# A change to a kernel

A Trainium2 kernel in raw Bass. Each change is traced through the code before it is run; then its result is given, and at the end why.

## The inputs

From the reference program:

~~~python
kernel_name = 'mk_decoder_preln_d1_seqx_r4_3f988f'
~~~

The reference program's inputs, by name, type and shape:

~~~text
x: float32 [4, 512, 512]
ctx_1024: float32 [4, 512, 256]
L0_attn_Wq: float32 [512, 512]
L0_attn_Wk: float32 [512, 512]
L0_attn_Wv: float32 [512, 512]
L0_attn_Wo: float32 [512, 512]
L0_xattn_Wq: float32 [128, 256]
L0_xattn_bq: float32 [128]
L0_xattn_Wk: float32 [128, 256]
L0_xattn_bk: float32 [128]
L0_ffn_gate_W_packed: int32 [4096, 256]
L0_ffn_gate_scales: float32 [4096, 16]
L0_ffn_up_W_packed: int32 [4096, 256]
L0_ffn_up_scales: float32 [4096, 16]
L0_ffn_down_W_packed: int32 [512, 2048]
L0_ffn_down_scales: float32 [512, 128]
~~~

## The kernel

This version passes the check below. Parts that the changes do not touch are left out, as marked.

~~~python
from contextlib import ExitStack
import numpy as np
import concourse.bass as bass
from concourse import mybir
F32 = mybir.dt.float32
F16 = mybir.dt.float16
I32 = mybir.dt.int32
U32 = mybir.dt.uint32
I16 = mybir.dt.int16
U8 = mybir.dt.uint8
ALU = mybir.AluOpType
ACT = mybir.ActivationFunctionType
AX = mybir.AxisListType
RMAX = bass.bass_isa.ReduceOp.max
P = 128
B, T, D = 4, 512, 512
HEADS, DH = 16, 32
C, DX = 256, 128
F = 4096
QBLOCK = 32
TT = T // P
KT = D // P
HG = HEADS // 4
UNITS = HG * TT
NB = F // 256
HALF = 768
EPS = 1e-5
XS = 2.0 ** 11
QS = 2.0 ** -18
# ... lines 30 to 36 left out
class Steps:
    def __init__(self, eng, sem, base, per):
        self.eng, self.sem, self.base, self.per, self.k = eng, sem, base, per, 0
    def mark(self, ins):
        ins.then_inc(self.sem, 1)
        self.k += 1
    def settle(self):
        self.eng.wait_ge(self.sem, self.base + self.k)
    def end(self):
        assert self.k == self.per, (self.k, self.per)
def decoder_layer(nc, x, ctx_1024, Wq, Wk, Wv, Wo, xWq, xbq, xWk, xbk, gate_p, gate_s, up_p, up_s, down_p, down_s, out):
    with ExitStack() as ctx:
        def sem(name):
            return ctx.enter_context(nc.semaphore(name))
        def psum(name, shape, dt):
            return ctx.enter_context(nc.psum_tensor(name, shape, dt))
        def keep(name, shape, dt):
# ... lines 54 to 59 stand in the diff
        fac = keep("fac", [P, 7], F32)
        ifac = keep("ifac", [P, 7], F32)
        col = keep("col", [P, 12], F32)
        C_EXP, C_NEXP, C_O, C_G, C_I, C_OUT, C_SG, C_SU, C_SD = (col[:, i:i + 1] for i in range(9))
        tmpc = keep("tmpc", [P, 4], F32)
        first = ExitStack()
        def sb(name, shape, dt):
            return first.enter_context(nc.sbuf_tensor(name, shape, dt))
        stack = sb("stack", [P, 2, HEADS, T], F16)
        w_raw = stack[:].rearrange("p a h t -> p (a h t)").bitcast(F32).rearrange("p (w k n) -> p w k n", w=4, k=KT)
        w_split = sb("w_split", [P, 2, 4, KT, D], F16)
        xn = sb("xn", [P, TT, D], F32)
        xt = sb("xt", [P, 2, KT, T], F16)
        qk = sb("qk", [P, 4, 2, T], F16)
        V = sb("V", [P, TT, D], F32)
        v_tail = sb("v_tail", [P, 2, D], F32)
        prob = sb("prob", [P, 2, 4, T], F32)
        prob_t = sb("prob_t", [P, 2, 4, T], F32)
        o_t = sb("o_t", [P, 2, HG, T], F16)
        att_t = sb("att_t", [P, 2, KT, T], F16)
        c_in = sb("c_in", [P, TT, C], F32)
        c_t = prob_t[:, 0, 0:2, :]
        qk_x = prob_t[:, 1, 0:2, :]
        e_p = prob[:, 0, :, :]
# ... lines 84 to 89 stand in the diff
        ones = V[:].rearrange("p t d -> p (t d)")[:, 0:5 * P]
        o_raw = o_t[:].rearrange("p a h t -> p (a h t)").bitcast(F32)
        gs_in = o_raw[:, 0:1024].rearrange("p (i n k) -> p i n k", i=2, k=D // QBLOCK)
        ds_in = o_raw[:, 1024:1536].rearrange("p (t k) -> p t k", t=KT)
        gu_st = [prob[0:16].rearrange("p a j t -> p (a j t)"), prob_t[0:16].rearrange("p a j t -> p (a j t)")]
        d_st = v_tail[:, 0]
        most = sb("most", [P, 7], F32)
        most_all = sb("most_all", [P, 7], F32)
        expo = sb("expo", [P, 2, 7], I32)
        pk_in = sb("pk_in", [P, 6, C], I32)
        pk_16 = sb("pk_16", [P, 6, C], F16)
        pk_t = sb("pk_t", [P, 2, HALF], I16)
        st6 = sb("st6", [P, TT, 6], F32)
        mv = sb("mv", [P, TT, 2], F32)
        var = sb("var", [P, TT], F32)
        rs = sb("rs", [P, 2, TT], F32)
# ... lines 106 to 113 stand in the diff
        first.close()
        second = ExitStack()
        def sb2(name, shape, dt):
            return second.enter_context(nc.sbuf_tensor(name, shape, dt))
        ring = sb2("ring", [P, 2, 8, 2, HALF], F16)
        xf = sb2("xf", [P, 2, 2, KT, T], F16)
        pk_in2 = sb2("pk_in2", [P, 2, HALF], I16)
        sc_in = sb2("sc_in", [P, 2, HALF], F32)
        bits = sb2("bits", [P, 2, HALF // 2], U32)
        codes = sb2("codes", [P, 2, HALF // 2], U32)
        w_full = sb2("w_full", [P, 2, HALF], F32)
        g_sb = sb2("g_sb", [P, 2, T], F32)
# ... lines 126 to 132 left out
        ld_w, ld_s, ld_x0, ld_x, ld_small = (sem(n) for n in ("ld_w", "ld_s", "ld_x0", "ld_x", "ld_small"))
        ld_ctx, ld_pk = sem("ld_ctx"), sem("ld_pk")
        const_ones, const_done = sem("const_ones"), sem("const_done")
        most_done, all_done, fac_step = sem("most_done"), sem("all_done"), sem("fac_step")
        w_hi, w_lo = sem("w_hi"), sem("w_lo")
        st_full, st_out, st_stored = sem("st_full"), sem("st_out"), sem("st_stored")
        xw_full, xw_done = sem("xw_full"), sem("xw_done")
        ln_step = [sem(f"ln{i}_step") for i in range(3)]
        ln_done = [sem(f"ln{i}_done") for i in range(3)]
        spread_full = [sem(f"spread{i}_full") for i in range(3)]
        spread_hi = [sem(f"spread{i}_hi") for i in range(3)]
        spread_lo = [sem(f"spread{i}_lo") for i in range(3)]
# ... lines 145 to 152 stand in the diff
            sem(n) for n in ("en_full", "en_max", "en_exp", "en_step", "att_full", "att_hi", "att_lo"))
        pk_conv, pk_full, pk_out0, pk_out1, pk_stored = (sem(n) for n in ("pk_conv", "pk_full", "pk_out0", "pk_out1", "pk_stored"))
        xf_stored = sem("xf_stored")
        in_pk, in_xf = [sem("in_pk0"), sem("in_pk1")], [sem("in_xf0"), sem("in_xf1")]
        dq_step, dq_full, dq_hi, dq_lo = (sem(n) for n in ("dq_step", "dq_full", "dq_hi", "dq_lo"))
        g_full, u_full, g_out, sq_out, cube_out, th_out = (sem(n) for n in ("g_full", "u_full", "g_out", "sq_out", "cube_out", "th_out"))
        gel_out, int_out, hid_hi, hid_lo, down_done, acc_full, acc_out = (
# ... lines 160 to 167 stand in the diff
            eng.sem_inc(passed, 1)
        def walk(body):
            def run(eng):
                with eng.Fori(0, B - 1) as n:
                    body(n, False)
                body(B - 1, True)
            return run
# ... lines 175 to 180 stand in the diff
            for i, src in enumerate((gate_s, up_s)):
                sp.dma_start(gs_in[:, i].rearrange("p (n r) k -> p n (r k)", r=2),
                             src.rearrange("(n p r) k -> p n (r k)", p=P, r=2)).then_inc(ld_s, 16)
            sp.dma_start(ds_in[:], down_s.rearrange("(t p) k -> p t k", p=P)).then_inc(ld_s, 16)
            for i, (w, bv) in enumerate(((xWq, xbq), (xWk, xbk))):
                sp.dma_start(xw[:, i], w).then_inc(ld_small, 16)
                sp.dma_start(xb[:, i:i + 1], bv.rearrange("(p a) -> p a", a=1)).then_inc(ld_small, 16)
            for b in range(1, B):
                sp.dma_start(X[:, b * TT:(b + 1) * TT, :], x[b].rearrange("(t p) d -> p t d", p=P)).then_inc(ld_x, 16)
            def load_ctx(n):
                if not isinstance(n, int) or n > 0:
                    sp.wait_ge(ct_full, n * 2)
# ... lines 193 to 206 stand in the diff
                for kk in range(2):
                    hb, piece = (0, kk) if i == 0 else (kk, 2 * (1 - kk))
                    dst = scale_t.rearrange("(n a) k c -> k n a c", a=2)[:, :, hb, 256 * piece:256 * piece + 256]
                    sp.dma_start(dst, gu_st[i][8 * kk:8 * kk + 8, :].rearrange("k (n c) -> k n c", n=NB)).then_inc(st_stored, 16)
            sp.wait_ge(st_out, 17)
# ... lines 212 to 241 stand in the diff
                sp.dma_start(pk_in2[:, slot], packed_t[bass.ds(hb, 1)].rearrange("a p c -> p (a c)")).then_inc(in_pk[ready], 16)
                rows = scale_t[bass.ds(hb, 1)]
                sp.dma_start(sc_in[:, slot], bass.AP(rows.tensor, rows.offset, [[HALF, 8], [0, 16], [1, HALF]])).then_inc(in_pk[ready], 16)
            def load_xf(b, slot, ready):
                sp.dma_start(xf[:, slot].rearrange("p a k t -> p (a k t)"),
                             xf_dram[bass.ds(b, 1)].rearrange("a p c -> p (a c)")).then_inc(in_xf[ready], 16)
            load_xf(0, 0, 0)
            for hb in range(4):
                if hb >= 2:
                    sp.wait_ge(dq_full, hb - 1)
                load_half(hb, hb % 2, hb % 2)
            def mlp_loads(i2, odd, dequant, nxt):
# ... lines 254 to 274 left out
            sp.wait_ge(out_stored, 16 * B)
        @block.gpsimd
        def _(pool):
            nc.gpsimd.memset(ones[:], 1.0).then_inc(const_ones, 1)
            pool.wait_ge(const_ones, 1)
            nc.gpsimd.affine_select(out=mask[:], in_=ones[:], compare_op=ALU.is_ge, fill=0.0, base=3 * P,
                                    pattern=[[-1, 5 * P]], channel_multiplier=1).then_inc(const_done, 1)
            nc.gpsimd.affine_select(out=ident[:], in_=ones[:, 0:P], compare_op=ALU.is_equal, fill=0.0, base=0,
# ... lines 283 to 288 stand in the diff
                pool.wait_ge(v_out, n * TT + TT)
                nc.gpsimd.tensor_tensor(v_tail[:, 1], V[:, 2], V[:, 3], ALU.add).then_inc(vt_step, 1)
                pool.wait_ge(vt_step, n * 2 + 1)
                nc.gpsimd.tensor_tensor(v_tail[:, 0], v_tail[:, 1], V[:, 1], ALU.add).then_inc(vt_step, 1)
# ... lines 293 to 307 stand in the diff
            def three(o, lhs, rhs, first, stop):
                pe.matmul(o, lhs(0), rhs(0), start=first, stop=False)
                pe.matmul(o, lhs(0), rhs(1), start=False, stop=False)
                return pe.matmul(o, lhs(1), rhs(0), start=False, stop=stop)
            def spread(st, n, banks):
                for k in range(KT):
                    for t in range(TT):
                        if st < 2:
                            src = xn[:, t, P * k:P * k + P]
                        else:
                            src = xn[:, t, 256 * (k // 2) + k % 2:256 * (k // 2) + 256:2]
                        mm = pe.transpose(bank[banks + k][:, P * t:P * t + P], src, ident[:])
                    mm.then_inc(spread_full[st], 1)
            def qkv(n):
                pe.wait_ge(spread_lo[0], n * KT + KT)
                for g in range(12):
                    bk = bank[g % 4]
                    if g >= 4:
                        pe.wait_ge(qk_lo, n * 8 + min(g - 3, 8))
                    for k in range(KT):
                        if g < 8:
                            w, c = g % 2, g // 2
                            mm = three(bk[:], lambda a: w_split[:, a, w, k, P * c:P * c + P], lambda a: xt[:, a, k, :], k == 0, k == KT - 1)
                        else:
# ... lines 332 to 381 stand in the diff
                    mm.then_inc(wo_full, 1)
            def mix(n):
                pe.wait_ge(spread_lo[1], n * KT + KT)
                pe.wait_ge(att_lo, n * KT + KT)
                for t in range(TT):
                    for k in range(KT):
                        mm = three(bank[t][:], lambda a: xt[:, a, k, P * t:P * t + P], lambda a: att_t[:, a, k, :], k == 0, k == KT - 1)
                    mm.then_inc(mix_full, 1)
            def context(n):
                pe.wait_ge(ld_ctx, n * 16 + 16)
                for cc in range(2):
                    for t in range(TT):
                        mm = pe.transpose(bank[4 + cc][:, P * t:P * t + P], c_in[:, t, P * cc:P * cc + P], ident[:])
                    mm.then_inc(ct_full, 1)
                pe.wait_ge(ct_done, n * 2 + 2)
                for i in range(2):
                    for cc in range(2):
                        mm = pe.matmul(bank[6 + i][:], xw_t[:, cc, i, :], c_t[:, cc, :], start=(cc == 0), stop=(cc == 1))
                    mm.then_inc(qkx_full, 1)
# ... lines 401 to 403 left out
                pe.wait_ge(en_step, n * 5 + 5)
                for k in range(KT):
# ... lines 406 to 427 stand in the diff
                    if i > 0:
                        pe.wait_ge(st_out, q + 1)
                    for e in range(4):
                        mm = pe.transpose(bank[q][0:16, P * e:P * e + P], gs_in[:, i, 4 * q + e, :], ident[:])
                    mm.then_inc(st_full, 1)
            pe.wait_ge(st_out, 9)
            for t in range(KT):
                mm = pe.transpose(bank[0][:, P * t:P * t + P], ds_in[:, t, :], ident[:])
            mm.then_inc(st_full, 1)
            pe.wait_ge(ld_small, 64)
            pe.wait_ge(st_out, 10)
            for cc in range(2):
                for i in range(2):
                    mm = pe.transpose(bank[1][:, 256 * cc + P * i:256 * cc + P * i + P], xw[:, i, P * cc:P * cc + P], ident[:])
            mm.then_inc(xw_full, 1)
# ... lines 443 to 447 left out
            qkv(0)
            pe.wait_ge(v_out, TT)
# ... lines 450 to 466 stand in the diff
                    qkv(n + 1)
                    pe.wait_ge(v_out, (n + 2) * TT)
# ... lines 469 to 471 left out
                if not last:
                    pe.wait_ge(x2_done, n * TT + TT)
                    context(n + 1)
                    pe.wait_ge(en_exp, (n + 2) * TT)
# ... lines 476 to 486 stand in the diff
                g4 = 4 * ((it // 4) % 2)
                nbl, r = s // 2, s % 2
# ... lines 489 to 492 left out
                for which in range(2):
                    done = (g_full, u_full)[which]
                    bk = bank[2 * (s % 2) + which]
                    if not (isinstance(it, int) and it == 0 and s < 2):
                        pe.wait_ge((sq_out, int_out)[which], 4 * it + s - 1)
                    for k in range(KT):
# ... lines 499 to 508 left out
                        mm = three(bk[:], w, lambda a: xf[:, par, a, k, :], k == 0, k == KT - 1)
                    mm.then_inc(done, 1)
            def down(it, par, s):
# ... lines 512 to 521 left out
                for t in range(TT):
                    mm = three(bank[4 + t][:], lambda a: hid[:, s % 2, a, P * t:P * t + P], w, s == 0, s == 3)
# ... lines 524 to 540 left out
        def _(act):
            def spread_heads(st, n, banks):
                for k in range(KT):
                    act.wait_ge(spread_full[st], n * KT + k + 1)
                    nc.scalar.activation(xt[:, 0, k, :], bank[banks + k][:], ACT.Copy, scale=XS).then_inc(spread_hi[st], 1)
            def qkv_heads(n):
                for g in range(12):
# ... lines 548 to 575 stand in the diff
                    nc.scalar.copy(c_t[:, cc, :], bank[4 + cc][:]).then_inc(ct_done, 1)
                for i in range(2):
                    act.wait_ge(qkx_full, n * 2 + i + 1)
                    nc.scalar.activation(qk_x[:, i, :], bank[6 + i][:], ACT.Identity, bias=xb[:, i:i + 1]).then_inc(qkx_done, 1)
                for m in range(TT):
                    act.wait_ge(en_max, n * TT + m + 1)
                    nc.scalar.activation(e_p[:, m, :], bank[m][:], ACT.Exp, bias=x_nm[:, m:m + 1],
                                         accum_out=x_den[:, m:m + 1]).then_inc(en_exp, 1)
                for k in range(KT):
                    act.wait_ge(att_full, n * KT + k + 1)
                    nc.scalar.copy(att_t[:, 0, k, :], bank[4 + k][:]).then_inc(att_hi, 1)
# ... lines 587 to 590 left out
            for i in range(2):
                for q in range(8):
                    act.wait_ge(st_full, 8 * i + q + 1)
                    nc.scalar.activation(gu_st[i][:, 512 * q:512 * q + 512], bank[q][0:16, :], ACT.Copy,
                                         scale=(C_SG, C_SU)[i][0:16]).then_inc(st_out, 1)
# ... lines 596 to 598 left out
            nc.scalar.copy(xw_t[:].rearrange("p a b c -> p (a b c)"), bank[1][:]).then_inc(xw_done, 1)
# ... lines 600 to 602 left out
            act.wait_ge(st_stored, 16 * (4 + NB))
            context(0)
            def body(n, last):
# ... lines 606 to 608 left out
                    exp(n, 0, j)
                for u in range(UNITS):
# ... lines 611 to 639 stand in the diff
                nc.scalar.copy(ring[:, 0, slot] if isinstance(slot, int) else ring[:, 0, bass.ds(slot, 1)].rearrange("p a b c -> p (a b) c"),
                               w_full[:]).then_inc(dq_hi, 1)
            def gate(it, s):
                q = s % 2
                step = 4 * it + s
                early = isinstance(it, int) and it == 0 and s < 2
# ... lines 646 to 648 left out
                nc.scalar.activation(g_sb[:, q], bank[2 * q][:], ACT.Copy, scale=C_G).then_inc(g_out, 1)
                if not early:
                    act.wait_ge(cube_out, step - 1)
                nc.scalar.activation(sq[:, q], bank[2 * q][:], ACT.Square, scale=C_G).then_inc(sq_out, 1)
                act.wait_ge(cube_out, step + 1)
                nc.scalar.activation(th[:, q], cube[:, q], ACT.Tanh, scale=GELU_A * GELU_B).then_inc(th_out, 1)
                act.wait_ge(int_out, step + 1)
                if not early:
                    act.wait_ge(down_done, step - 1)
                nc.scalar.copy(hid[:, q, 0], inter[:, q]).then_inc(hid_hi, 1)
            def iteration(it, deq, nxt):
                for s in range(4):
                    if s < 3:
                        gate(it, s + 1)
# ... lines 663 to 670 stand in the diff
            gate(0, 0)
            iteration(0, True, True)
# ... lines 673 to 678 left out
        def _(dve):
            def norm(st, n):
                steps = Steps(dve, ln_step[st], n * LN_STEPS, LN_STEPS)
                tile = lambda t: X[:, t, :] if isinstance(t, int) else X[:, bass.ds(t, 1), :].rearrange("p a d -> p (a d)")
# ... lines 683 to 705 left out
            def spread_tails(st, n, banks):
                for k in range(KT):
                    dve.wait_ge(spread_hi[st], n * KT + k + 1)
                    nc.vector.scalar_tensor_tensor(xt[:, 1, k, :], bank[banks + k][:], XS, xt[:, 0, k, :],
                                                   ALU.mult, ALU.subtract).then_inc(spread_lo[st], 1)
            def qkv_tails(n):
                for g in range(8):
                    dve.wait_ge(qk_hi, n * 8 + g + 1)
                    nc.vector.scalar_tensor_tensor(qk[:, g % 4, 1, :], bank[g % 4][:], QS, qk[:, g % 4, 0, :],
# ... lines 715 to 753 stand in the diff
                    at = n * TT + t
                    xv = X[:, at, :] if isinstance(at, int) else X[:, bass.ds(at, 1), :].rearrange("p a d -> p (a d)")
                    nc.vector.scalar_tensor_tensor(xv, bank[banks + t][:], factor, xv, ALU.mult, ALU.add).then_inc(done, 1)
                alone(dve, done, n * TT + TT)
            def context(n):
# ... lines 759 to 762 left out
                nc.vector.reciprocal(x_rden[:], x_den[:]).then_inc(en_step, 1)
                dve.wait_ge(en_step, n * 5 + 1)
                for m in range(TT):
                    nc.vector.tensor_scalar(e_p[:, m, :], e_p[:, m, :], x_rden[:, m:m + 1], AS, ALU.mult, ALU.mult).then_inc(en_step, 1)
# ... lines 767 to 812 left out
            steps.mark(nc.vector.tensor_tensor(C_OUT, tmpc[:, 0:1], r(SD), ALU.mult))
            steps.settle()
            steps.end()
            for w in range(4):
                dve.wait_ge(w_hi, w + 1)
                nc.vector.scalar_tensor_tensor(w_split[:, 1, w], w_raw[:, w], fac[:, w:w + 1], w_split[:, 0, w],
                                               ALU.mult, ALU.subtract).then_inc(w_lo, 1)
            spread_tails(0, 0, 0)
            dve.wait_ge(w_lo, 4)
# ... lines 822 to 828 stand in the diff
                    norm(0, n + 1)
                for j in range(4):
                    row_max(n, 0, j)
                    if j > 0:
                        shift(n, 0, j - 1)
# ... lines 834 to 861 stand in the diff
                residual(n, wo_full, 4, C_O, x1_done)
                norm(1, n)
                if not last:
                    qkv_tails(n + 1)
                spread_tails(1, n, 4)
                residual(n, mix_full, 0, 1.0 / (XS * AS), x2_done)
                norm(2, n)
# ... lines 869 to 882 stand in the diff
                dve.wait_ge(in_pk[par], 32 * (hb // 2) + 32)
                words = pk_in2[:, par].bitcast(U32)
# ... lines 885 to 969 left out
~~~

## The check

Each version is built for the chip and then run in the instruction-level simulator with its race detector on. The run must end, and the outputs must be finite and agree with the reference within bounds. A version can fail by a data race, a semaphore race, a deadlock, NaN or inf, wrong values, a read of memory that it has not written, or a refusal by the build. The simulator fills memory that was never written with NaN and refuses most reads of bytes that still belong to an earlier tile. The race detector takes semaphore waits and drains, with what follows from them, as order. Queue order serves between TensorE's matmuls and transposes, except in the row-tile case below; on another engine it does not order a compute instruction's write after an earlier compute instruction's read, whatever the distance. It also counts as data races, when nothing orders them, two engines on one PSUM bank and 32-partition quadrant, reads included; two matmuls from different row tiles of one tiling mode into one bank and quadrant; and two Pool instructions in which different Q7 cores both read or both write the same 16 partitions, the cores being counted from each operand's start partition. A wait on an engine's compute instruction covers its earlier compute instructions. Most reads of SBUF or PSUM bytes last written under another tensor's name are refused, padding included.

## Change 1, to the kernel above

~~~diff
--- before.py
+++ after.py
@@ -54,6 +54,7 @@
             return ctx.enter_context(nc.sbuf_tensor(name, shape, dt))
         packed_t = nc.dram_tensor("packed_t", (2 * NB, P, HALF), I16, kind="Internal").ap()
         scale_t = nc.dram_tensor("scale_t", (2 * NB, 8, HALF), F32, kind="Internal").ap()
+        qk_dram = nc.dram_tensor("qk_dram", (2, 2, D, T), F16, kind="Internal").ap()
         xf_dram = nc.dram_tensor("xf_dram", (B, P, 2 * KT * T), F16, kind="Internal").ap()
         bank = [psum(f"bank{i}", [P, 512], F32) for i in range(8)]
         X = keep("X", [P, B * TT, D], F32)
@@ -84,6 +85,9 @@
         xw = sb("xw", [P, 2, C], F32)
         xw_t = sb("xw_t", [P, 2, 2, DX], F32)
         xb = sb("xb", [P, 2], F32)
+        o_sum = sb("o_sum", [P, T], F32)
+        r_den = sb("r_den", [P, 2, P], F32)
+        counts = sb("counts", [P, 3, 32], F32)
         mask = sb("mask", [P, 5 * P], F32)
         ident = sb("ident", [P, P], F32)
         ident16 = sb("ident16", [P, P], F16)
@@ -106,8 +110,6 @@
         rsi = sb("rsi", [P, TT], I32)
         mx = sb("mx", [P, 2, 4], F32)
         nmx = sb("nmx", [P, 2, 4], F32)
-        den = sb("den", [P, 2, 4], F32)
-        rden = sb("rden", [P, 2, 4], F32)
         x_nm = sb("x_nm", [P, 4], F32)
         x_den = sb("x_den", [P, 4], F32)
         x_rden = sb("x_rden", [P, 4], F32)
@@ -145,8 +147,8 @@
         qkv_full, qk_hi, qk_lo, v_out, vt_step = (sem(n) for n in ("qkv_full", "qk_hi", "qk_lo", "v_out", "vt_step"))
         stacked = [sem(f"stacked{i}") for i in range(4)]
         s_full, max_done, shift_done, exp_done = (sem(n) for n in ("s_full", "max_done", "shift_done", "exp_done"))
-        den_step, norm_done, t_full = sem("den_step"), sem("norm_done"), sem("t_full")
-        pt_act, pt_dve, av_done, o_hi, o_lo = (sem(n) for n in ("pt_act", "pt_dve", "av_done", "o_hi", "o_lo"))
+        qk_in, t_full = [sem(f"qk_in{i}") for i in range(4)], sem("t_full")
+        pt_act, pt_dve, av_done, o_step, o_hi, o_lo = (sem(n) for n in ("pt_act", "pt_dve", "av_done", "o_step", "o_hi", "o_lo"))
         wo_full, x1_done, mix_full, x2_done = (sem(n) for n in ("wo_full", "x1_done", "mix_full", "x2_done"))
         ct_full, ct_done, qkx_full, qkx_done = (sem(n) for n in ("ct_full", "ct_done", "qkx_full", "qkx_done"))
         en_full, en_max, en_exp, en_step, att_full, att_hi, att_lo = (
@@ -160,8 +162,7 @@
             sem(n) for n in ("gel_out", "int_out", "hid_hi", "hid_lo", "down_done", "acc_full", "acc_out"))
         out_stored, passed = sem("out_stored"), sem("passed")
         LN_STEPS = 4 + 4 + 3 + 9
-        DEN_STEPS = {0: 2, 1: 2, 2: 1, 3: 1}
-        UNIT_DEN = [sum(DEN_STEPS[v % TT] for v in range(u)) for u in range(UNITS + 1)]
+        ROWS = 4 * UNITS
         wide = [min(T, (i + 2) * P) for i in range(TT)]
         def alone(eng, sem, value):
             eng.wait_ge(sem, value)
@@ -175,6 +176,7 @@
         block = ctx.enter_context(nc.Block())
         @block.sync
         def _(sp):
+            sp.sem_inc(xf_stored, 16)
             sp.dma_start(X[:, 0:TT, :], x[0].rearrange("(t p) d -> p t d", p=P)).then_inc(ld_x0, 16)
             for w, src in enumerate((Wq, Wk, Wv, Wo)):
                 sp.dma_start(w_raw[:, w], src.rearrange("(k p) n -> p k n", p=P)).then_inc(ld_w, 16)
@@ -193,14 +195,20 @@
                 sp.dma_start(c_in[:], ctx_1024[n].rearrange("(t p) c -> p t c", p=P) if isinstance(n, int)
                              else ctx_1024[bass.ds(n, 1)].rearrange("a (t p) c -> p (a t) c", p=P)).then_inc(ld_ctx, 16)
             def stack_heads(n):
+                def fetch(g):
+                    c, which = g // 2, g % 2
+                    sp.wait_ge(qk_in[g % 4], n * 32 + 16 * (g // 4) + 16)
+                    for part in range(4):
+                        hl = part % 2 if which == 0 else part // 2
+                        sp.dma_start(stack[32 * part:32 * part + 32, which, 4 * c:4 * c + 4, :],
+                                     qk_dram[which, hl, P * c:P * c + P, :].rearrange("(j d) t -> d j t", d=DH)).then_inc(stacked[g % 4], 16)
                 for g in range(2 * HG):
                     c, which = g // 2, g % 2
                     sp.wait_ge(qk_lo, n * 2 * HG + g + 1)
-                    for j in range(4):
-                        for part in range(4):
-                            hl = part % 2 if which == 0 else part // 2
-                            sp.dma_start(stack[32 * part:32 * part + 32, which, 4 * c + j, :],
-                                         qk[32 * j:32 * j + 32, g % 4, hl, :]).then_inc(stacked[g % 4], 16)
+                    sp.dma_start(qk_dram[which, :, P * c:P * c + P, :].rearrange("a p t -> p a t"), qk[:, g % 4]).then_inc(qk_in[g % 4], 16)
+                    if g > 0:
+                        fetch(g - 1)
+                fetch(2 * HG - 1)
             load_ctx(0)
             for i in range(2):
                 sp.wait_ge(st_out, 8 * (i + 1))
@@ -212,30 +220,34 @@
             for nb in range(NB):
                 sp.dma_start(scale_t[2 * nb + 1, :, 256:768], d_st[8 * nb:8 * nb + 8, :]).then_inc(st_stored, 16)
             stack_heads(0)
+            def load_packed(nb):
+                for i, src in enumerate((gate_p, up_p)):
+                    rows = src.rearrange("(n p r) w -> n p r w", p=P, r=2)
+                    sp.dma_start(pk_in[:, 2 * i:2 * i + 2, :], rows[bass.ds(nb, 1)].rearrange("a p r w -> p (a r) w")).then_inc(ld_pk, 16)
+                cols = down_p.rearrange("(t p) (n w) -> n p t w", p=P, w=P)
+                sp.dma_start(pk_in[:, 4:6, :].rearrange("p a (b w) -> p (a b) w", w=P),
+                             cols[bass.ds(nb, 1)].rearrange("a p t w -> p (a t) w")).then_inc(ld_pk, 16)
             def body(n, last):
-                if not last:
-                    load_ctx(n + 1)
-                    stack_heads(n + 1)
+                first_nb = n * (NB // B)
+                load_packed(first_nb)
                 for r in range(NB // B):
-                    nb = n * (NB // B) + r
-                    if r > 0 or not isinstance(n, int) or n > 0:
-                        pass
-                    sp.wait_ge(pk_conv, nb)
-                    for i, src in enumerate((gate_p, up_p)):
-                        rows = src.rearrange("(n p r) w -> n p r w", p=P, r=2)
-                        sp.dma_start(pk_in[:, 2 * i:2 * i + 2, :], rows[bass.ds(nb, 1)].rearrange("a p r w -> p (a r) w")).then_inc(ld_pk, 16)
-                    cols = down_p.rearrange("(t p) (n w) -> n p t w", p=P, w=P)
-                    sp.dma_start(pk_in[:, 4:6, :].rearrange("p a (b w) -> p (a b) w", w=P),
-                                 cols[bass.ds(nb, 1)].rearrange("a p t w -> p (a t) w")).then_inc(ld_pk, 16)
+                    nb = first_nb + r
+                    if r + 1 < NB // B:
+                        sp.wait_ge(pk_conv, nb + 1)
+                        load_packed(nb + 1)
                     sp.wait_ge(pk_out0, nb + 1)
                     sp.dma_start(packed_t[bass.ds(2 * nb, 1)].rearrange("a p c -> p (a c)"), pk_t[:, 0]).then_inc(pk_stored, 16)
                     sp.wait_ge(pk_out1, nb + 1)
                     sp.dma_start(packed_t[bass.ds(2 * nb + 1, 1)].rearrange("a p c -> p (a c)"), pk_t[:, 1]).then_inc(pk_stored, 16)
+                sp.wait_ge(pk_stored, 32 * (first_nb + NB // B))
+                if not last:
+                    load_ctx(n + 1)
+                    stack_heads(n + 1)
                 sp.wait_ge(spread_lo[2], (n + 1) * KT)
                 sp.dma_start(xf_dram[bass.ds(n, 1)].rearrange("a p c -> p (a c)"),
                              xt[:].rearrange("p a k t -> p (a k t)")).then_inc(xf_stored, 16)
             walk(body)(sp)
-            sp.wait_ge(xf_stored, 16 * B)
+            sp.wait_ge(xf_stored, 16 * B + 16)
             sp.wait_ge(pk_stored, 16 * 2 * NB)
             sp.wait_ge(st_stored, 16 * (4 + NB))
             def load_half(hb, slot, ready):
@@ -283,6 +295,8 @@
                                     pattern=[[-1, P]], channel_multiplier=1).then_inc(const_done, 1)
             nc.gpsimd.affine_select(out=ident16[:], in_=ones[:, 0:P], compare_op=ALU.is_equal, fill=0.0, base=0,
                                     pattern=[[-1, P]], channel_multiplier=1).then_inc(const_done, 1)
+            for i in range(3):
+                nc.gpsimd.memset(counts[:, i, :], 1.0 + i).then_inc(const_done, 1)
             pool.wait_ge(most_done, 7)
             nc.gpsimd.partition_all_reduce(most_all[:], most[:], P, RMAX).then_inc(all_done, 1)
             def value_sums(n):
@@ -293,15 +307,16 @@
             pool.wait_ge(st_stored, 16 * (4 + NB))
             value_sums(0)
             def body(n, last):
-                if not last:
-                    value_sums(n + 1)
                 for r in range(NB // B):
                     nb = n * (NB // B) + r
-                    pool.wait_ge(ld_pk, (nb + 1) * 48)
-                    alone(pool, pk_full, 2 * nb)
+                    if r > 0:
+                        pool.wait_ge(pk_full, 2 * nb)
+                    alone(pool, ld_pk, (nb + 1) * 48)
                     nc.gpsimd.tensor_copy(pk_16[:].rearrange("p a w -> p (a w)"),
                                           pk_in[:].rearrange("p a w -> p (a w)").bitcast(U8)
                                           .rearrange("p (c four) -> p c four", four=4)[:, :, 0]).then_inc(pk_conv, 1)
+                if not last:
+                    value_sums(n + 1)
             walk(body)(pool)
         @block.tensor
         def _(pe):
@@ -332,50 +347,55 @@
                             s = g - 8
                             mm = three(bk[:], lambda a: xt[:, a, k, P * s:P * s + P], lambda a: w_split[:, a, 2, k, :], k == 0, k == KT - 1)
                     mm.then_inc(qkv_full, 1)
-            def scores(n, u):
+            def scores(n, u, j):
                 hg, i = u // TT, u % TT
-                if i == 0:
+                if i == 0 and j == 0:
                     for g in (2 * hg, 2 * hg + 1):
-                        pe.wait_ge(stacked[g % 4], n * 512 + 256 * (g // 4) + 256)
-                for j in range(4):
-                    if u > 0:
-                        pe.wait_ge(exp_done, n * 4 * UNITS + 4 * (u - 1) + j + 1)
-                    h = 4 * hg + j
-                    pe.matmul(bank[j][:, 0:wide[i]], stack[:, 0, h, P * i:P * i + P], stack[:, 1, h, 0:wide[i]],
-                              start=True, stop=True).then_inc(s_full, 1)
-            def turn(n, u):
+                        pe.wait_ge(stacked[g % 4], n * 128 + 64 * (g // 4) + 64)
+                if u > 0:
+                    pe.wait_ge(exp_done, n * ROWS + 4 * (u - 1) + j + 1)
+                h = 4 * hg + j
+                pe.matmul(bank[j][:, 0:wide[i]], stack[:, 0, h, P * i:P * i + P], stack[:, 1, h, 0:wide[i]],
+                          start=True, stop=True).then_inc(s_full, 1)
+            def turn(n, u, j):
                 i = u % TT
-                for j in range(4):
-                    pe.wait_ge(norm_done, n * 4 * UNITS + 4 * u + j + 1)
-                    if j < 2 and u == 0:
-                        pass
-                    elif j == 1:
-                        pe.wait_ge(pt_dve, n * UNITS + u)
-                    elif j == 0:
+                pe.wait_ge(exp_done, n * ROWS + 4 * u + j + 1)
+                if j >= 2:
+                    pe.wait_ge(pt_act, n * 3 * UNITS + 3 * u + j - 1)
+                elif u > 0:
+                    if j == 0:
                         pe.wait_ge(pt_act, n * 3 * UNITS + 3 * u)
                     else:
-                        pe.wait_ge(pt_act, n * 3 * UNITS + 3 * u + j - 1)
-                    for k in range(wide[i] // P):
-                        mm = pe.transpose(bank[4 + j % 2][:, P * k:P * k + P], prob[:, u % 2, j, P * k:P * k + P], ident[:])
-                    mm.then_inc(t_full, 1)
+                        pe.wait_ge(pt_dve, n * UNITS + u)
+                    if i == 0:
+                        pe.wait_ge((pk_out0, pk_out1)[j], n * (NB // B) + u // TT)
+                for k in range(wide[i] // P):
+                    mm = pe.transpose(bank[4 + j % 2][:, P * k:P * k + P], prob[:, u % 2, j, P * k:P * k + P], ident[:])
+                mm.then_inc(t_full, 1)
             def values(n, u):
                 hg, i = u // TT, u % TT
                 pe.wait_ge(pt_act, n * 3 * UNITS + 3 * u + 3)
                 pe.wait_ge(pt_dve, n * UNITS + u + 1)
                 if u == 0:
                     pe.wait_ge(vt_step, n * 2 + 2)
-                if i == 0 and hg >= 2:
-                    pe.wait_ge(o_lo, n * HG + hg - 1)
+                if u >= 2:
+                    pe.wait_ge(o_step, n * 2 * UNITS + 2 * u - 2)
                 blocks = wide[i] // P
-                for k in range(blocks):
-                    v = v_tail[:, i, :] if i < 2 and k == blocks - 1 else V[:, k, :]
-                    for j in range(4):
-                        h = 4 * hg + j
-                        mm = pe.matmul(bank[6 + hg % 2][32 * j:32 * j + 32, P * i:P * i + P], v[:, DH * h:DH * h + DH],
-                                       prob_t[:, u % 2, j, P * k:P * k + P], start=(k == 0), stop=(k == blocks - 1))
+                out_bank = bank[6 + u % 2]
+                for what in range(2):
+                    for k in range(blocks):
+                        beyond = k == blocks - 1 and i < TT - 1
+                        v = v_tail[:, i, :] if beyond and i < 2 else V[:, k, :]
+                        for j in range(4):
+                            h = 4 * hg + j
+                            lhs = v[:, DH * h:DH * h + DH] if what == 0 else counts[:, TT - 2 - i if beyond else 0, :]
+                            mm = pe.matmul(out_bank[32 * j:32 * j + 32, P * what:P * what + P], lhs,
+                                           prob_t[:, u % 2, j, P * k:P * k + P], start=(k == 0), stop=(k == blocks - 1))
                 mm.then_inc(av_done, 1)
             def out_proj(n):
                 pe.wait_ge(o_lo, n * HG + HG)
+                pe.wait_ge(pk_out0, (n + 1) * (NB // B))
+                pe.wait_ge(pk_out1, (n + 1) * (NB // B))
                 for t in range(TT):
                     for k in range(KT):
                         mm = three(bank[4 + t][:], lambda a: o_t[:, a, k, P * t:P * t + P], lambda a: w_split[:, a, 3, k, :], k == 0, k == KT - 1)
@@ -406,22 +426,22 @@
                     for m in range(TT):
                         mm = pe.transpose(bank[4 + k][:, P * m:P * m + P], e_p[:, m, P * k:P * k + P], ident[:])
                     mm.then_inc(att_full, 1)
-            def repack(n):
-                for r in range(NB // B):
-                    nb = n * (NB // B) + r
-                    pe.wait_ge(pk_conv, nb + 1)
-                    for half in range(2):
-                        use = 2 * r + half
-                        if use >= 4:
-                            pe.wait_ge((pk_out0, pk_out1)[half], nb - 1)
-                        bk = bank[use % 4][:].bitcast(F16)
-                        tiles = [[(0, 0), (1, 0)], [(0, 1), (1, 1)], [(2, 0), (3, 0)]] if half == 0 else \
-                                [[(2, 1), (3, 1)], [(4, 0), (4, 1)], [(5, 0), (5, 1)]]
-                        for q in range(3):
-                            for e, (a, w) in enumerate(tiles[q]):
-                                mm = pe.transpose(bk[:, 256 * q + P * e:256 * q + P * e + P], pk_16[:, a, P * w:P * w + P], ident16[:])
-                        mm.then_inc(pk_full, 1)
-            pe.wait_ge(const_done, 3)
+            def repack(n, r):
+                nb = n * (NB // B) + r
+                pe.wait_ge(pk_conv, nb + 1)
+                for half in range(2):
+                    if half == 0:
+                        pe.wait_ge(pt_act, n * 3 * UNITS + 3 * (TT * r + 3) + 3)
+                    else:
+                        pe.wait_ge(pt_dve, n * UNITS + TT * r + 4)
+                    bk = bank[4 + half][:].bitcast(F16)
+                    tiles = [[(0, 0), (1, 0)], [(0, 1), (1, 1)], [(2, 0), (3, 0)]] if half == 0 else \
+                            [[(2, 1), (3, 1)], [(4, 0), (4, 1)], [(5, 0), (5, 1)]]
+                    for q in range(3):
+                        for e, (a, w) in enumerate(tiles[q]):
+                            mm = pe.transpose(bk[:, 256 * q + P * e:256 * q + P * e + P], pk_16[:, a, P * w:P * w + P], ident16[:])
+                    mm.then_inc(pk_full, 1)
+            pe.wait_ge(const_done, 6)
             pe.wait_ge(ld_s, 48)
             for i in range(2):
                 for q in range(8):
@@ -450,17 +470,21 @@
             context(0)
             def body(n, last):
                 pe.wait_ge(att_lo, n * KT + KT)
-                scores(n, 0)
+                for j in range(4):
+                    scores(n, 0, j)
                 for u in range(UNITS):
-                    if u + 1 < UNITS:
-                        scores(n, u + 1)
-                    if u > 0:
-                        values(n, u - 1)
-                    turn(n, u)
+                    for j in range(4):
+                        if u + 1 < UNITS:
+                            scores(n, u + 1, j)
+                        if j == 2 and u > 0:
+                            values(n, u - 1)
+                        turn(n, u, j)
+                    if u % TT == TT - 1:
+                        repack(n, u // TT)
                 values(n, UNITS - 1)
                 if not last:
                     pe.wait_ge(ln_done[0], n + 2)
-                    pe.wait_ge(exp_done, (n + 1) * 4 * UNITS)
+                    pe.wait_ge(exp_done, (n + 1) * ROWS)
                     spread(0, n + 1, 0)
                 out_proj(n)
                 if not last:
@@ -476,11 +500,8 @@
                     pe.wait_ge(att_lo, (n + 2) * KT)
                 else:
                     pe.wait_ge(x2_done, n * TT + TT)
-                repack(n)
                 pe.wait_ge(ln_done[2], n + 1)
                 spread(2, n, 4)
-                pe.wait_ge(pk_out0, (n + 1) * (NB // B))
-                pe.wait_ge(pk_out1, (n + 1) * (NB // B))
                 pe.wait_ge(spread_lo[2], (n + 1) * KT)
             walk(body)(pe)
             def gate_up(it, par, s):
@@ -548,28 +569,34 @@
                     act.wait_ge(qkv_full, n * 12 + g + 1)
                     if g < 8:
                         if g >= 4:
-                            act.wait_ge(stacked[g % 4], n * 512 + 256)
+                            act.wait_ge(qk_in[g % 4], n * 32 + 16)
                         elif not isinstance(n, int) or n > 0:
-                            act.wait_ge(stacked[g % 4], n * 512)
+                            act.wait_ge(qk_in[g % 4], n * 32)
                         nc.scalar.activation(qk[:, g % 4, 0, :], bank[g % 4][:], ACT.Copy, scale=QS).then_inc(qk_hi, 1)
                     else:
                         nc.scalar.copy(V[:, g - 8, :], bank[g % 4][:]).then_inc(v_out, 1)
             def exp(n, u, j):
                 i = u % TT
-                act.wait_ge(shift_done, n * 4 * UNITS + 4 * u + j + 1)
+                act.wait_ge(shift_done, n * ROWS + 4 * u + j + 1)
                 if u >= 2:
-                    act.wait_ge(t_full, n * 4 * UNITS + 4 * (u - 2) + j + 1)
-                nc.scalar.activation(prob[:, u % 2, j, 0:wide[i]], bank[j][:, 0:wide[i]], ACT.Exp, bias=nmx[:, u % 2, j:j + 1],
-                                     scale=C_EXP, accum_out=den[:, u % 2, j:j + 1]).then_inc(exp_done, 1)
+                    act.wait_ge(t_full, n * ROWS + 4 * (u - 2) + j + 1)
+                nc.scalar.activation(prob[:, u % 2, j, 0:wide[i]], bank[j][:, 0:wide[i]], ACT.Exp,
+                                     bias=nmx[:, u % 2, j:j + 1]).then_inc(exp_done, 1)
             def turned(n, u, j):
                 i = u % TT
-                act.wait_ge(t_full, n * 4 * UNITS + 4 * u + j + 1)
+                act.wait_ge(t_full, n * ROWS + 4 * u + j + 1)
                 if u >= 2:
                     act.wait_ge(av_done, n * UNITS + u - 1)
                 nc.scalar.copy(prob_t[:, u % 2, j, 0:wide[i]], bank[4 + j % 2][:, 0:wide[i]]).then_inc(pt_act, 1)
             def out_head(n, hg):
-                act.wait_ge(av_done, n * UNITS + 4 * hg + 4)
-                nc.scalar.activation(o_t[:, 0, hg, :], bank[6 + hg % 2][:], ACT.Copy, scale=QS).then_inc(o_hi, 1)
+                act.wait_ge(o_step, n * 2 * UNITS + 8 * hg + 8)
+                nc.scalar.copy(o_t[:, 0, hg, :], o_sum[:]).then_inc(o_hi, 1)
+            def repacked(n, r):
+                nb = n * (NB // B) + r
+                act.wait_ge(pk_full, 2 * nb + 1)
+                if r > 0:
+                    act.wait_ge(pk_stored, 32 * nb)
+                nc.scalar.copy(pk_t[:, 0], bank[4][:].bitcast(F16)[:, 0:HALF]).then_inc(pk_out0, 1)
             def context(n):
                 for cc in range(2):
                     act.wait_ge(ct_full, n * 2 + cc + 1)
@@ -611,29 +638,25 @@
                     for j in range(4):
                         if u + 1 < UNITS:
                             exp(n, u + 1, j)
-                        if j > 0:
-                            turned(n, u, j - 1)
-                    if u > 0 and u % 4 == 0:
-                        out_head(n, u // 4 - 1)
+                        if j < 3:
+                            turned(n, u, j)
+                    if u % TT == TT - 1:
+                        repacked(n, u // TT)
+                    if u % TT == 1 and u > TT:
+                        out_head(n, u // TT - 1)
                 out_head(n, HG - 1)
                 if not last:
-                    if not isinstance(n, int) or n > 0:
-                        act.wait_ge(xf_stored, n * 16)
+                    act.wait_ge(xf_stored, n * 16 + 16)
                     spread_heads(0, n + 1, 0)
                     qkv_heads(n + 1)
-                elif B > 1:
-                    act.wait_ge(xf_stored, n * 16)
+                else:
+                    act.wait_ge(xf_stored, n * 16 + 16)
                 spread_heads(1, n, 4)
                 if not last:
                     context(n + 1)
-                for r in range(NB // B):
-                    nb = n * (NB // B) + r
-                    act.wait_ge(pk_full, 2 * nb + 1)
-                    act.wait_ge(pk_stored, 32 * nb)
-                    nc.scalar.copy(pk_t[:, 0], bank[2 * r % 4][:].bitcast(F16)[:, 0:HALF]).then_inc(pk_out0, 1)
                 spread_heads(2, n, 4)
             walk(body)(act)
-            act.wait_ge(xf_stored, 16 * B)
+            act.wait_ge(xf_stored, 16 * B + 16)
             act.wait_ge(pk_stored, 16 * 2 * NB)
             def dequant(hb, slot):
                 act.wait_ge(dq_full, hb + 1)
@@ -663,8 +686,8 @@
                     elif nxt:
                         gate(it + 1, 0)
                     if s == 0 and deq:
-                        if not isinstance(it, int) or it >= 4:
-                            act.wait_ge(down_done, 4 * (it // 4) * 4)
+                        if not isinstance(it, int) or it > 0:
+                            act.wait_ge(down_done, 4 * it)
                         dequant(it + 4, (it + 4) % 8)
             for hb in range(4):
                 dequant(hb, hb)
@@ -715,39 +738,39 @@
                                                    ALU.mult, ALU.subtract).then_inc(qk_lo, 1)
             def row_max(n, u, j):
                 i = u % TT
-                alone(dve, s_full, n * 4 * UNITS + 4 * u + j + 1)
+                alone(dve, s_full, n * ROWS + 4 * u + j + 1)
                 nc.vector.tensor_tensor_reduce(out=bank[j][:, 0:wide[i]], in0=bank[j][:, 0:wide[i]],
-                                               in1=mask[:, P * (3 - i):P * (3 - i) + wide[i]], scale=1.0,
+                                               in1=mask[:, P * (3 - i):P * (3 - i) + wide[i]], scale=C_EXP,
                                                scalar=0.0 if i < TT - 1 else NEG, op0=ALU.mult, op1=ALU.max,
                                                accum_out=mx[:, u % 2, j:j + 1]).then_inc(max_done, 1)
             def shift(n, u, j):
-                dve.wait_ge(max_done, n * 4 * UNITS + 4 * u + j + 1)
-                nc.vector.tensor_scalar(nmx[:, u % 2, j:j + 1], mx[:, u % 2, j:j + 1], C_NEXP, None, ALU.mult).then_inc(shift_done, 1)
-            def recip(n, u):
-                i = u % TT
-                base = n * UNIT_DEN[UNITS] + UNIT_DEN[u]
-                dve.wait_ge(exp_done, n * 4 * UNITS + 4 * u + 4)
-                beyond = T - wide[i]
-                if DEN_STEPS[i] == 2:
-                    nc.vector.scalar_tensor_tensor(den[:, u % 2, :], prob[:, u % 2, :, wide[i] - 1], float(beyond), den[:, u % 2, :],
-                                                   ALU.mult, ALU.add).then_inc(den_step, 1)
-                    dve.wait_ge(den_step, base + 1)
-                nc.vector.reciprocal(rden[:, u % 2, :], den[:, u % 2, :]).then_inc(den_step, 1)
-                dve.wait_ge(den_step, base + DEN_STEPS[i])
-            def normalise(n, u, j):
-                w = wide[u % TT]
-                nc.vector.tensor_scalar(prob[:, u % 2, j, 0:w], prob[:, u % 2, j, 0:w], rden[:, u % 2, j:j + 1], None,
-                                        ALU.mult).then_inc(norm_done, 1)
+                dve.wait_ge(max_done, n * ROWS + 4 * u + j + 1)
+                nc.vector.tensor_scalar(nmx[:, u % 2, j:j + 1], mx[:, u % 2, j:j + 1], -1.0, None, ALU.mult).then_inc(shift_done, 1)
             def turned(n, u):
                 i = u % TT
-                dve.wait_ge(t_full, n * 4 * UNITS + 4 * u + 4)
+                dve.wait_ge(t_full, n * ROWS + 4 * u + 4)
                 if u >= 2:
                     dve.wait_ge(av_done, n * UNITS + u - 1)
                 nc.vector.tensor_copy(prob_t[:, u % 2, 3, 0:wide[i]], bank[5][:, 0:wide[i]]).then_inc(pt_dve, 1)
+            def divide(n, u):
+                hg, i = u // TT, u % TT
+                dve.wait_ge(av_done, n * UNITS + u + 1)
+                nc.vector.reciprocal(r_den[:, u % 2, :], bank[6 + u % 2][:, P:2 * P]).then_inc(o_step, 1)
+                if i == 0 and hg > 0:
+                    dve.wait_ge(o_hi, n * HG + hg)
+                    dve.wait_ge(o_lo, n * HG + hg)
+                dve.wait_ge(o_step, n * 2 * UNITS + 2 * u + 1)
+                nc.vector.scalar_tensor_tensor(o_sum[:, P * i:P * i + P], bank[6 + u % 2][:, 0:P], QS, r_den[:, u % 2, :],
+                                               ALU.mult, ALU.mult).then_inc(o_step, 1)
             def out_tail(n, hg):
                 dve.wait_ge(o_hi, n * HG + hg + 1)
-                nc.vector.scalar_tensor_tensor(o_t[:, 1, hg, :], bank[6 + hg % 2][:], QS, o_t[:, 0, hg, :],
-                                               ALU.mult, ALU.subtract).then_inc(o_lo, 1)
+                nc.vector.tensor_tensor(o_t[:, 1, hg, :], o_sum[:], o_t[:, 0, hg, :], ALU.subtract).then_inc(o_lo, 1)
+            def repacked(n, r):
+                nb = n * (NB // B) + r
+                dve.wait_ge(pk_full, 2 * nb + 2)
+                if r > 0:
+                    dve.wait_ge(pk_stored, 32 * nb)
+                nc.vector.tensor_copy(pk_t[:, 1], bank[5][:].bitcast(F16)[:, 0:HALF]).then_inc(pk_out1, 1)
             def residual(n, full, banks, factor, done):
                 for t in range(TT):
                     dve.wait_ge(full, n * TT + t + 1)
@@ -822,7 +845,7 @@
             qkv_tails(0)
             context(0)
             context_tails(0)
-            dve.wait_ge(const_done, 3)
+            dve.wait_ge(const_done, 6)
             dve.wait_ge(ld_x, 16 * (B - 1))
             def body(n, last):
                 if not last:
@@ -834,28 +857,25 @@
                 shift(n, 0, 3)
                 for u in range(UNITS):
                     nxt = u + 1 < UNITS
-                    if u > 0:
-                        turned(n, u - 1)
-                    if nxt:
-                        row_max(n, u + 1, 0)
-                        row_max(n, u + 1, 1)
-                        shift(n, u + 1, 0)
-                    recip(n, u)
-                    normalise(n, u, 0)
-                    normalise(n, u, 1)
-                    if nxt:
-                        row_max(n, u + 1, 2)
-                        shift(n, u + 1, 1)
-                    normalise(n, u, 2)
-                    if nxt:
-                        row_max(n, u + 1, 3)
-                        shift(n, u + 1, 2)
-                    normalise(n, u, 3)
+                    for j in range(4):
+                        if u > 0 and j == 0:
+                            turned(n, u - 1)
+                            if u % TT == 0:
+                                repacked(n, u // TT - 1)
+                        if nxt:
+                            row_max(n, u + 1, j)
+                            if j > 0:
+                                shift(n, u + 1, j - 1)
+                        if u > 1 and j == 2:
+                            divide(n, u - 2)
+                            if u % TT == 1 and u > TT:
+                                out_tail(n, u // TT - 1)
                     if nxt:
                         shift(n, u + 1, 3)
-                    if u > 0 and u % 4 == 0:
-                        out_tail(n, u // 4 - 1)
                 turned(n, UNITS - 1)
+                repacked(n, HG - 1)
+                divide(n, UNITS - 2)
+                divide(n, UNITS - 1)
                 out_tail(n, HG - 1)
                 if not last:
                     spread_tails(0, n + 1, 0)
@@ -869,14 +889,9 @@
                 if not last:
                     context(n + 1)
                     context_tails(n + 1)
-                for r in range(NB // B):
-                    nb = n * (NB // B) + r
-                    dve.wait_ge(pk_full, 2 * nb + 2)
-                    dve.wait_ge(pk_stored, 32 * nb)
-                    nc.vector.tensor_copy(pk_t[:, 1], bank[(2 * r + 1) % 4][:].bitcast(F16)[:, 0:HALF]).then_inc(pk_out1, 1)
                 spread_tails(2, n, 4)
             walk(body)(dve)
-            dve.wait_ge(xf_stored, 16 * B)
+            dve.wait_ge(xf_stored, 16 * B + 16)
             dve.wait_ge(pk_stored, 16 * 2 * NB)
             def dequant(hb, slot, par):
                 steps = Steps(dve, dq_step, hb * 6, 6)
~~~

### Trace

1. Hunks in order.
 - DRAM: `qk_dram` [2,2,512,512] fp16 added.
 - SBUF: `o_sum`, `r_den`, `counts` added; `den`, `rden` removed.
 - Semaphores: `den_step`, `norm_done` go; `qk_in[4]`, `o_step` arrive. `ROWS = 64`.
 - SP: `xf_stored` pre-incremented by 16. stays; `stack_heads` goes through DRAM with one store and four fetches per g. Packed loads run one ahead.
 - Pool: three `counts` memsets; `value_sums(n+1)` after the conversions; `pk_full` wait only for r > 0.
 - PE: `scores`/`turn` per j; `values` writes bank 6+u%2, columns 0:256; `repack(n, r)` in banks 4 and 5 after each fourth unit; `const_done` 6.
 - ACT: qk slot reuse waits `qk_in`; `exp` loses scale and accumulator; `out_head` copies `o_sum` at u%4==1; `repacked` moves into the loop; a `down_done` wait is rewritten.
 - DVE: `row_max` scales by `C_EXP`; `recip`/`normalise` go; `divide`, `repacked` arrive; `out_tail` moves inside the j loop.

2. Is the denominator arithmetic right? For i=0, `wide` is 256 and blocks is 2. Block 1 is beyond, and `v_tail[:,0]` is V1+V2+V3; `counts[:, 2]` holds 3.0. For i=1, index 1 holds 2.0. For i=2, block 3 uses V3 and index 0 holds 1.0. For i=3 nothing is beyond. The ones stationary gives every one of the 32 output rows the same sum, so `r_den` matches `o_sum`'s layout. `mx` is now scaled and `nmx` is its negative, so `Exp` without scale agrees. The weights and the exponent hold.

3. Do the two groups in one bank disturb each other? what=0 finishes all k before what=1 starts. The start of what=1 clears only bits of the quadrant, never data, as the Trainium skill's PSUM page says. The four j write separate quadrants. In `divide`, each instruction has one PSUM tensor input; `r_den` and `o_sum` are in SBUF. These operands are legal.

4. Bank 6+u%2 reuse: `pe.wait_ge(o_step, n*32 + 2*u - 2)`. At u=2 it needs 2, the two increments of `divide(0)`. At u=15 it needs 28, covering units 0 to 13. Closed by that line.

5. Does the in-loop repack jam? After u=3 PE half 0 waits `pt_act` 12, which ACT gives by `turned(3,2)`. Half 1 waits `pt_dve` 4, which DVE gives at u=4, j=0 through `turned(3)`, before `repacked(0)`. PE `turn(4,0)` needs `pk_out0` 1, given by ACT right after its u=3 loop; `turn(4,1)` needs `pk_out1` 1, given by DVE at u=4, j=0. Pool's conversion needs 48 of `ld_pk`, issued by SP after `stack_heads(0)`. Progress continues.

6. Do waits on `stacked` still name one set of increments? Old ACT waited `stacked[g % 4]` at 256 before refilling the slot. New ACT waits `qk_in[g % 4]` at 16, only the store. `fetch(4)` on SP waits `qk_in[0]` at 32, a chain through ACT, DVE and the second store; nothing there waits on `stacked[0]`. Both add 64 to `stacked[0]`, and PE `scores(0,0,0)` waits for 64. The Trainium skill's DMA page says completion is not FIFO per issuing engine and that two DMAs sharing one semaphore can fill each other's count. Whether a mixture can meet that wait is a doubt left open here.

7. Does `out_tail` inside the j loop meet `out_head`? DVE at u=5: j=0 runs `turned(4)` and `row_max(6,0)`. j=1 runs `row_max(6,1)` and `shift(6,0)`. j=2 runs `row_max(6,2)`, `shift(6,1)`, then `divide(n,3)`. Then `if u % TT == 1 and u > TT` holds (5%4=1, 5>4), so `out_tail(n, 0)` executes `dve.wait_ge(o_hi, n*4 + 1)`. At n=0 this needs `o_hi` 1. `shift(6,2)` comes only at j=3.

8. Who increments `o_hi`? Only `out_head` on ACT. ACT at u=5 runs the whole j loop first: `exp(6,0)`, `turned(5,0)`, `exp(6,1)`, `turned(5,1)`, `exp(6,2)`. The last one waits `shift_done` at 4*6+2+1 = 27. DVE has issued shifts through (6,1), which make 26. `out_head(n, 0)` stands after the j loop, at `if u % TT == 1 and u > TT`. At u=4 that condition is false, so no earlier call exists.

9. Can anything break this? ACT waits for the 27th shift. The 27th shift lies behind DVE's wait for `o_hi`. `o_hi` lies behind ACT's wait. Both streams are in order and no third engine increments either semaphore. Reaching the point needs `divide(3)`, hence `av_done` 4: PE runs `values(3)` at u=4, j=2, with `o_step` 4 from `divide(0)` and `divide(1)` at DVE u=2 and 3. It is reachable. The cycle closes in the first batch on every schedule.

10. Does `o_sum` have its own hazard? `divide` at i=0, hg>0 waits `o_hi` and `o_lo` at hg, so the overwrite of quarter 0 is ordered. That happens at DVE u=6, which is never reached.

11. Remaining places. `xf_stored` starts at 16 and the waits become n*16+16 and 16*B+16, consistent. The `pk_t` reuse across batches is covered for SP by `sp.wait_ge(pk_stored, 32 * (first_nb + NB // B))`, before the transfers on which the next batch's scores depend. The removed `UNIT_DEN` has no printed use left. `down_done` at 4*it is given after `down` of iteration it-1; its issue lines are left out.

12. Weighing. A `stacked` count mix, if there is one, is met earlier, and the detector may name it as a semaphore race. The DVE/ACT cycle at u=5 needs no unlucky timing and prevents the run from ending. The certain fault ranks first: the forecast is a hang between `exp(0,6,2)` and `out_tail(0,0)`, with the semaphore race as the main alternative.

Verdict before the run: it deadlocks (chance of passing: 3 in 100).

### Result

The version deadlocked.

~~~text
DeadlockException: Deadlock detected!
simulate(): machine quiescent with 14 timeline(s) still parked — deadlock:
  Core 0: ACT waits for DVE, DVE waits for ACT.
  The program has branches, so an instruction said to be still to come may never run.
  Core 0: ACT is stuck at I-5962 (EventSemaphore, just before kernel.py:583): shift_done (Sem145) is 26 and must be >= 27. DVE I-7292 (TensorScalarPtr, kernel.py:748) adds 1 on each pass of its loop, and DVE is stuck in that loop at I-7530; 127 more instructions would add to it.
  Core 0: DVE is stuck at I-7530 (TensorTensor, kernel.py:767): o_hi (Sem156) is 0 and must be >= 1. ACT I-5979 (TensorCopy, kernel.py:593) would add 1, but comes 8 instructions after I-5962, where ACT is stuck; 7 more instructions would add to it.
  Core 0: PL is stuck at I-9421 (FusedRegOps, just before kernel.py:315): pk_full (Sem174) is 2 and must be >= 4. PE I-1202 (Matmult, kernel.py:442) adds 1 on each pass of its loop, and PE is stuck in that loop at I-1360; 1
~~~

## Trying a fix

Steps 7 to 9 found it: `shift_done` 26 of 27 is ACT at `exp(0,6,2)`; `o_hi` 0 of 1 is DVE in `out_tail(0,0)`. Moving that call behind `shift(n, u + 1, 3)` frees both. Step 6's doubt about the `stacked` count gets its own wait in `fetch`.

~~~diff
--- before.py
+++ after.py
@@ -199,4 +199,6 @@
                     c, which = g // 2, g % 2
                     sp.wait_ge(qk_in[g % 4], n * 32 + 16 * (g // 4) + 16)
+                    if g >= 4:
+                        sp.wait_ge(stacked[g % 4], n * 128 + 64)
                     for part in range(4):
                         hl = part % 2 if which == 0 else part // 2
@@ -869,8 +871,8 @@
                         if u > 1 and j == 2:
                             divide(n, u - 2)
-                            if u % TT == 1 and u > TT:
-                                out_tail(n, u // TT - 1)
                     if nxt:
                         shift(n, u + 1, 3)
+                    if u % TT == 1 and u > TT:
+                        out_tail(n, u // TT - 1)
                 turned(n, UNITS - 1)
                 repacked(n, HG - 1)
~~~

At u=5 all 28 shifts precede the wait for `o_hi`, so ACT ends its j loop and runs `out_head`; `divide(4)` at u=6 then finds `o_hi` and `o_lo` at 1. Units 9 and 13 repeat this. The second `fetch` on each `stacked` semaphore follows the first 64 counts. The patch adds no SBUF or semaphore. The main remaining risk is a fault in the later batches or the second phase that the hang hid. Chance of passing: 80 in 100.

The patched version passed the check.

The pass confirms that the moved `out_tail` cures the hang, in the simulator, as it was not run on a chip. It leaves the j loop, so DVE meets the `o_hi` wait only after all four shifts of the trip. The new `stacked` wait makes SP hold each second `fetch` until the first has landed; eight semaphores, one per g, were not tried. No run tested that hunk alone.

## Why change 1 failed

The rule comes from the code: each engine passes its own waits in order, so two engines that each wait for something that stands only behind the other's wait never move. Before the change `out_tail` stood after `shift(n, u + 1, 3)`, so ACT was owed nothing more in that trip. A chip would hang too: the hang page of the Trainium skill names an unsatisfiable set of semaphore waits as a cause.

The trace in hindsight. Steps 7 to 9 decided it. The recounts agree: `o_step` 4 for `values(3)`, `pt_act` 12. Step 6's doubt is closed by order in the patched version: the second `fetch` comes after the counts that `scores` waits for. The failing run stopped on the deadlock, not on the semaphore race that step 12 allowed. Step 11 need not lean on left-out lines for `down_done`: `gate(it, 1)`, just before `dequant`, already waits for `step - 1`, which is 4*it when it > 0.

To carry over. When a change moves a call that waits on another engine, list what the waiting engine gives only after that wait, and check that the other engine reaches its increment without needing any of it, directly or through a third engine.
